# A change to a kernel

A Trainium2 kernel in raw Bass. Each change is traced through the code before it is run; then its result is given, and at the end why.

## The inputs

From the reference program:

~~~python
kernel_name = 'mk_gnn_preln_d2_gnn_r32_4d8591'
~~~

The reference program's inputs, by name, type and shape:

~~~text
x: float32 [50000, 128]
src: int32 [50000]
dst: int32 [50000]
edge_type_130: int32 [50000]
edge_weight: float32 [50000]
L0_gnn_W_in: float32 [128, 128]
L0_gnn_b_in: float32 [128]
L0_gnn_W1: float32 [128, 128]
L0_gnn_att1_src: float32 [4, 32]
L0_gnn_att1_dst: float32 [4, 32]
L0_gnn_bias1: float32 [128]
L0_gnn_W2: float32 [128, 128]
L0_gnn_att2_src: float32 [4, 32]
L0_gnn_att2_dst: float32 [4, 32]
L0_gnn_bias2: float32 [128]
L0_gnn_g1: float32 [128]
L0_gnn_be1: float32 [128]
L0_gnn_g2: float32 [128]
L0_gnn_be2: float32 [128]
L0_gnn_Wo1: float32 [128, 128]
L0_gnn_bo1: float32 [128]
L0_gnn_Wo2: float32 [128, 128]
L0_gnn_bo2: float32 [128]
L0_gnn_w_hop: float32 [128]
L0_gnn_W_out: float32 [128, 128]
L0_gnn_b_out: float32 [128]
L1_gnn_rel_emb: float32 [130, 128]
L1_gnn_neigh_w: float32 [128, 128]
L1_gnn_gamma: float32 [128]
L1_gnn_beta: float32 [128]
~~~

## The kernel

This version passes the check below. Parts that the changes do not touch are left out, as marked.

~~~python
from contextlib import ExitStack
import numpy as np
import concourse.bass as bass
from concourse import mybir
F32 = mybir.dt.float32
I32 = mybir.dt.int32
ALU = mybir.AluOpType
ACT = mybir.ActivationFunctionType
AX = mybir.AxisListType
N = 50000
C = 128
H = 4
D = C // H
A = 4
POOL_SETUP = 14
SL = 3
# ... lines 17 to 22 stand in the diff
GW = C + 2 * H
PW = C + 2 * H
HW = C + 1
CW = 3 * HW + 1
# ... lines 27 to 30 left out
ODE_STEPS = 4
DT = 1.0 / ODE_STEPS
class Steps:
    def __init__(self, eng, sem, i=None, per_iteration=0, base=0):
        self.eng, self.sem, self.i, self.per, self.base, self.n = eng, sem, i, per_iteration, base, 0
# ... lines 36 to 41 left out
    def wait(self):
        self.eng.wait_ge(self.sem, self.value())
# ... lines 44 to 46 left out
class Phase:
# ... lines 48 to 59 left out
    def sems(self, name, n=SL):
        return [self.sem(f"{name}{s}") for s in range(n)]
    def sb(self, name, shape, dt=F32):
        return self.stack.enter_context(self.nc.sbuf_tensor(f"{self.tag}_{name}", shape, dt))
    def sbs(self, name, shape, dt=F32, n=SL):
        return [self.sb(f"{name}{s}", shape, dt) for s in range(n)]
    def ps(self, name):
        return self.stack.enter_context(self.nc.psum_tensor(f"{self.tag}_{name}", [128, 512], F32))
    def pss(self, name, n=SL):
        return [self.ps(f"{name}{s}") for s in range(n)]
    def block(self):
        self.stack.callback(self.clear)
        return self.stack.enter_context(self.nc.Block())
class Pace:
    def __init__(self, eng, sem):
# ... lines 75 to 83 stand in the diff
def row(v):
    return v.rearrange("(a n) -> a n", a=1)
VECTORS = ("b_in", "g1", "be1", "g2", "be2", "bo1", "bo2", "gamma", "beta", "w_hop")
WEIGHTS = ("W_in", "Wo1", "Wo2", "W_out", "W1", "W2")
def setup(nc, t, d, r):
    with Phase(nc, "su") as ph:
# ... lines 90 to 93 left out
        zeroed = ph.sem("zeroed")
# ... lines 95 to 110 left out
        stored = ph.sem("stored")
        dsti = ph.sb("dsti", [128, EC], I32)
        dstf = ph.sb("dstf", [128, EC + 1])
        nd = ph.sb("nd", [128, 1], I32)
        isl = ph.sb("isl", [128, EC])
        ones_e = ph.sb("ones_e", [128, EC])
        real = ph.sb("real", [128, EC])
        sidf = ph.sb("sidf", [128, EC])
        sidx = ph.sb("sidx", [128, EC], I32)
# ... lines 120 to 125 stand in the diff
        half = ph.sb("half", [128, 4])
        asd = [ph.sb(f"asd{l}", [128, 2 * H]) for l in range(2)]
        raw = ph.sb("raw", [128, 6, 128])
# ... lines 129 to 150 left out
                                  d[k][h:h + 1, :].rearrange("a n -> n a")))
        @block.sync
        def _(sp):
# ... lines 154 to 160 stand in the diff
            for name, lo, w in (("pg", 0, PW), ("pc", PW, CW), ("p1", PW, HW + 1), ("p2", PW, HW + 1), ("pl", PW + CW, LW)):
                sp.dma_start(t[name][NULL:NULL + 1, :], nrow[:, lo:lo + w]).then_inc(stored, 16)
# ... lines 163 to 175 stand in the diff
            st.link(nc.gpsimd.memset(nrow[:, :], 0.0))
            nc.gpsimd.memset(nrow[:, C + H:PW], -BIG).then_inc(zeroed, 1)
            nc.gpsimd.memset(nrow[:, PW + CW + C:PW + CW + C + 1], 1.0).then_inc(zeroed, 1)
            st.link(nc.gpsimd.memset(r["ident"][:, :], 0.0))
            st.link(nc.gpsimd.affine_select(out=r["ident"][:, :], in_=r["ident"][:, :], compare_op=ALU.not_equal,
# ... lines 181 to 185 left out
            st.done(nc.gpsimd.iota(eidx[:, :], pattern=[[1, EC]], base=0, channel_multiplier=EC))
# ... lines 187 to 199 left out
        def _(pe):
            ident = r["ident"]
# ... lines 202 to 226 left out
            nc.tensor.matmul(pa[:, 0:128], wbt[:, :], r["Wa"][:, :], start=True, stop=True)
            nc.tensor.matmul(pa[:, 128:129], r["Wa"][:, :], r["bo2"][:, :], start=True, stop=True).then_inc(m_done, 1)
        @block.vector
        def _(dve):
# ... lines 231 to 253 left out
            v_.tensor_copy(dfb[:, 1, :], dstf[:, EC - 1:EC].broadcast_to([128, 128])).then_inc(ends_ready, 1)
# ... lines 255 to 270 left out
            v_.memset(u[:, :], float(1.0 / np.sqrt(np.float32(C)))).then_inc(uv_ready, 1)
# ... lines 272 to 285 left out
            for o, src, m in ((r["W_in"], raw[:, 0, :], 0), (r["Wa"], raw[:, 1, :], 1), (r["Wb"], raw[:, 2, :], 2),
                              (wbt, wt[:, 2, :], 2), (r["W_out"], raw[:, 3, :], 3)):
                v_.tensor_scalar(o[:, :], src, rn[:, m:m + 1], None, ALU.mult).then_inc(scaled, 1)
            dve.wait_ge(m_done, 1)
            st.link(v_.tensor_copy(r["WbWa"][:, :], pa[:, 0:128]))
            st.link(v_.tensor_copy(vec[:, :], pa[:, 128:129]))
            for k in range(2 * ODE_STEPS + 1):
                st.link(v_.scalar_tensor_tensor(r["tanh_bias"][:, k:k + 1], vec[:, :], k * DT / 2, r["bo1"][:, :],
# ... lines 294 to 313 stand in the diff
def over(v, n):
    return v.unsqueeze(3).broadcast_to(list(v.shape) + [n])
class Norms:
# ... lines 317 to 321 left out
    def measure(self, nc, st, pace, rows, s):
        for a in range(A):
            last = nc.vector.bn_stats(self.stats[:, s * A + a, :], rows[:, a, :])
# ... lines 325 to 330 left out
        v_ = nc.vector
# ... lines 332 to 355 left out
def node_in(nc, t, d, r):
    with Phase(nc, "ni") as ph:
# ... lines 358 to 368 left out
        stored = ph.sems("stored")
# ... lines 370 to 380 left out
        pt = ph.pss("pt")
# ... lines 382 to 385 left out
        def _(sp):
            def load_x(i, s):
                sp.dma_start(x[s][:, :, :].rearrange("p a c -> p (a c)"), node_rows(d["x"], i, s)).then_inc(x_in[s], 16)
            def load_idx(i, s):
                sp.dma_start(sidx[s][:, :], edge_columns(t["sidx"], i, s)).then_inc(idx_in[s], 16)
                sp.dma_start(eidx[s][:, :], edge_columns(t["eidx"], i, s)).then_inc(idx_in[s], 16)
            def store(i, s):
                sp.dma_start(node_rows(t["g"], i, s), g[s][:, :, :].rearrange("p a c -> p (a c)")).then_inc(stored[s], 16)
                sp.dma_start(node_rows(t["ed"], i, s), ed[s][:, :, :].rearrange("p a c -> p (a c)")).then_inc(stored[s], 16)
            def body(i):
                seen, used = value(sp, i + 1), value(sp, i * 64 + 64)
                if not isinstance(i, int):
                    before, was = sp.snap(i), sp.snap(i - 1)
                    for s in range(SL):
                        sp.wait_ge(g_ready[s], before)
# ... lines 401 to 422 left out
            def body(i):
                for s in range(SL):
                    pool.wait_ge(idx_in[s], i * 32 + 32)
                    pace.tick()
                    for a in range(A):
                        nc.gpsimd.indirect_dma_start(out=t["last_edge"], out_offset=at(sidx[s][:, a:a + 1]),
                                                     in_=eidx[s][:, a:a + 1], in_offset=None).then_inc(scattered[s], 16)
# ... lines 430 to 452 left out
        def _(pe):
            def body(i):
# ... lines 455 to 459 left out
                        last = nc.tensor.transpose(pt[s][:, a * 128:(a + 1) * 128], xn[s][:, a, :], r["ident"][:, :])
                    last.then_inc(turned[s], 1)
                for s in range(SL):
                    pe.wait_ge(relu_done[s], i + 1)
                    nc.tensor.matmul(pt[s][:, :], r["W_in"][:, :], xt[s][:, :], start=True, stop=True).then_inc(h_done[s], 1)
# ... lines 465 to 471 left out
        def _(act):
            def body(i):
                for s in range(SL):
                    act.wait_ge(turned[s], i + 1)
                    nc.scalar.activation(xt[s][:, :], pt[s][:, :], ACT.Relu).then_inc(relu_done[s], 1)
                for s in range(SL):
                    act.wait_ge(h_done[s], i + 1)
                    nc.scalar.activation(ht[s][:, :], pt[s][:, :], ACT.Gelu_apprx_tanh,
                                         bias=r["b_in"][:, 0:1]).then_inc(gelu_done[s], 1)
# ... lines 481 to 514 left out
def gat_edges(nc, t, d, r, tag, g_name, ed_name):
    with Phase(nc, tag) as ph:
# ... lines 517 to 523 left out
        stored = ph.sems("stored")
        srci = ph.sbs("srci", [128, A], I32)
        dsti = ph.sbs("dsti", [128, A], I32)
        rows = ph.sbs("rows", [128, A, GW])
# ... lines 528 to 530 left out
        arg = ph.sbs("arg", [128, 2, A, H])
# ... lines 532 to 538 left out
        def _(sp):
# ... lines 540 to 542 left out
            def store(i, s):
                sp.dma_start(edge_rows(t["pg"], i, s), out[s][:, :, :]).then_inc(stored[s], 16)
# ... lines 545 to 575 left out
            def body(i):
                for s in range(SL):
                    act.wait_ge(arg_ready[s], i + 1)
                    nc.scalar.activation(wts[s][:, :, :, :], arg[s][:, :, :, :], ACT.Exp).then_inc(exp_done[s], 1)
            rounds(act, body)
        @block.vector
        def _(dve):
            v_ = nc.vector
            before = out[SL - 1]
# ... lines 585 to 587 left out
            def body(i):
                st = Steps(dve, step, i, K)
                for s in range(SL):
# ... lines 591 to 616 left out
                    for a in range(A):
                        was = prev[:, 0:C] if a == 0 else o[:, a - 1, 0:C]
# ... lines 619 to 631 left out
def softmax_fix(nc, t, d, r, tag, name, heads, width):
    per = C // heads
    sums, tops = C, C + heads
    with Phase(nc, tag) as ph:
# ... lines 636 to 648 left out
        arg = ph.sb("arg", [128, heads, 128])
# ... lines 650 to 673 left out
                    last = nc.tensor.matmul(p[:, h * 128:(h + 1) * 128], mb[:, h, :], r["ident"][:, :], start=True, stop=True)
# ... lines 675 to 728 left out
    v_ = nc.vector
# ... lines 730 to 736 left out
    v_ = nc.vector
# ... lines 738 to 751 left out
def gat_nodes(nc, t, d, r, layer):
    own_rows, gain, shift = (("g", "g1", "be1"), ("g2", "g2", "be2"))[layer - 1]
    project_next = layer == 1
    with Phase(nc, f"gn{layer}") as ph:
# ... lines 756 to 768 left out
        stored = ph.sems("stored")
# ... lines 770 to 775 left out
        arg = ph.sbs("arg", [128, 2, A, H])
# ... lines 777 to 782 left out
        pt = ph.pss("pt")
# ... lines 784 to 789 left out
        def _(sp):
            def load_idx(i, s):
                sp.dma_start(idx[s][:, :], node_rows(t["last_edge"][0:NP, :], i, s)).then_inc(idx_in[s], 16)
            def load_own(i, s):
                sp.dma_start(own[s][:, :, :].rearrange("p a c -> p (a c)"), node_rows(t[own_rows], i, s)).then_inc(own_in[s], 16)
            def store(i, s):
                if project_next:
                    sp.dma_start(node_rows(t["g2"], i, s), g[s][:, :, :].rearrange("p a c -> p (a c)")).then_inc(stored[s], 16)
                    sp.dma_start(node_rows(t["ed2"], i, s), ed[s][:, :, :].rearrange("p a c -> p (a c)")).then_inc(stored[s], 16)
                else:
                    sp.dma_start(turned_rows(t["y0"], i, s), ht[s][:, :]).then_inc(stored[s], 16)
            result = g_ready if project_next else ht_ready
            def body(i):
# ... lines 803 to 806 left out
                if not isinstance(i, int):
                    before, was = sp.snap(i), sp.snap(i - 1)
                    for s in range(SL):
                        sp.wait_ge(result[s], before)
# ... lines 811 to 829 left out
            def body(i):
                for s in range(SL):
                    pool.wait_ge(idx_in[s], i * 16 + 16)
                    if not isinstance(i, int):
                        pool.wait_ge(mixed[s], i)
                    pace.tick()
                    gather_rows(nc, near[s], t["pg"][0:EP + 1, :], idx[s], near_in[s])
# ... lines 837 to 876 left out
                        last = nc.tensor.transpose(pt[s][:, a * 128:(a + 1) * 128], y[s][:, a, :], r["ident"][:, :])
# ... lines 878 to 887 left out
        def _(act):
            def body(i):
                for s in range(SL):
                    act.wait_ge(arg_ready[s], i + 1)
                    nc.scalar.activation(f[s][:, :, :, :], arg[s][:, :, :, :], ACT.Exp).then_inc(exp_done[s], 1)
# ... lines 893 to 895 left out
                for s in range(SL):
                    act.wait_ge(turned[s], i + 1)
                    if not isinstance(i, int) and not project_next:
                        act.wait_ge(stored[s], i * 16)
                    nc.scalar.activation(ht[s][:, :], pt[s][:, :], ACT.Identity, bias=r[shift][:, 0:1],
                                         scale=r[gain][:, 0:1]).then_inc(ht_ready[s], 1)
# ... lines 902 to 989 stand in the diff
            def look_up(i, e):
                s, a = e // A, e % A
                if a == 0:
                    pool.wait_ge(srci_in[s], i * 16 + 16)
                    if not isinstance(i, int):
                        pool.wait_ge(look_out[s], i * 16)
# ... lines 996 to 1126 stand in the diff
    stores = 1 if k == 3 else 2
    with Phase(nc, f"h{k}") as ph:
        idx_in = ph.sems("idx_in")
        rows_in = ph.sems("rows_in")
# ... lines 1131 to 1133 left out
        stored = ph.sems("stored")
        pool_pace = ph.sem("pool_pace")
        idx = ph.sbs("idx", [128, A], I32)
        rows = ph.sbs("rows", [128, A, width])
# ... lines 1138 to 1143 left out
        def _(sp):
            def load(i, s):
                sp.dma_start(idx[s][:, :], edge_columns(index, i, s)).then_inc(idx_in[s], 16)
            def store(i, s):
                lo = (k - 1) * HW
                if k < 3:
                    sp.dma_start(edge_rows(t[f"p{k}"], i, s), out[s][:, :, :]).then_inc(stored[s], 16)
                    sp.dma_start(edge_rows(t["pc"], i, s, lo, lo + HW), out[s][:, :, 0:HW]).then_inc(stored[s], 16)
                else:
                    sp.dma_start(edge_rows(t["pc"], i, s, lo, CW), out[s][:, :, :]).then_inc(stored[s], 16)
# ... lines 1154 to 1169 left out
            def body(i):
                for s in range(SL):
                    if not isinstance(i, int):
                        pool.wait_ge(row_ready[s], i)
                    pool.wait_ge(idx_in[s], i * 16 + 16)
                    pace.tick()
                    gather_rows(nc, rows[s], source, idx[s], rows_in[s])
            rounds(pool, body)
        @block.vector
        def _(dve):
# ... lines 1180 to 1182 left out
            def body(i):
                st = Steps(dve, step, i, K)
                for s in range(SL):
# ... lines 1186 to 1198 left out
                    for a in range(A):
                        was = prev[:, 0:HW] if a == 0 else o[:, a - 1, 0:HW]
# ... lines 1201 to 1209 left out
def hop_fix(nc, t, d, r, k):
    name, width = (("p1", HW + 1), ("p2", HW + 1), ("pc", CW))[k - 1]
    with Phase(nc, f"hf{k}") as ph:
# ... lines 1213 to 1221 left out
        def _(pe):
            nc.tensor.matmul(pc[:, 0:HW + 1], r["carry"][:, :], r["tail"][:, 0:HW + 1], start=True, stop=True).then_inc(summed, 1)
# ... lines 1224 to 1242 left out
def hop_nodes(nc, t, d, r):
    with Phase(nc, "hn") as ph:
# ... lines 1245 to 1270 left out
        arg = ph.sbs("arg", [128, A, 4])
# ... lines 1272 to 1278 left out
        pt = ph.pss("pt")
# ... lines 1280 to 1284 left out
        def _(sp):
# ... lines 1286 to 1295 left out
            def body(i, more=True):
                gathered, used = value(sp, i * 64 + 64), value(sp, i + 1)
                before, was = (0, 0) if isinstance(i, int) and i == 0 else (value(sp, i), value(sp, i - 1))
# ... lines 1299 to 1332 left out
            def body(i):
                for s in range(SL):
                    pool.wait_ge(idx_in[s], i * 16 + 16)
                    if not isinstance(i, int):
                        pool.wait_ge(weighted[s], i)
                    pace.tick()
                    gather_rows(nc, near[s], t["pc"][0:EP + 1, :], idx[s], near_in[s])
# ... lines 1340 to 1406 left out
                            last = nc.tensor.matmul(pt[s][:, a * 128:(a + 1) * 128], part[s][:, a, k, :], r["ident"][:, :],
                                                    start=(k == 0), stop=(k == 3))
# ... lines 1409 to 1442 left out
def relation_edges(nc, t, d, r):
    with Phase(nc, "re") as ph:
# ... lines 1445 to 1454 left out
        stored = ph.sems("stored")
        pool_pace = ph.sem("pool_pace")
        srci = ph.sbs("srci", [128, A], I32)
# ... lines 1458 to 1466 left out
        arg = ph.sbs("arg", [128, 2, A])
# ... lines 1468 to 1473 left out
        def _(sp):
# ... lines 1475 to 1482 left out
            def store(i, s):
                sp.dma_start(edge_rows(t["pl"], i, s), out[s][:, :, :]).then_inc(stored[s], 16)
# ... lines 1485 to 1500 left out
            def body(i):
                for s in range(SL):
                    if not isinstance(i, int):
                        pool.wait_ge(row_ready[s], i)
                    pool.wait_ge(idx_in[s], i * 32 + 32)
                    pace.tick()
                    gather_rows(nc, hs[s], t["h2"], srci[s], rows_in[s])
                    gather_rows(nc, hd[s], t["h2"], dsti[s], rows_in[s])
# ... lines 1509 to 1511 left out
            def body(i):
                for s in range(SL):
                    pe.wait_ge(hot_ready[s], i * 2 + 2)
                    for a in range(A):
                        o, c = pr[s][:, a * 128:(a + 1) * 128], slice(a * 128, (a + 1) * 128)
                        nc.tensor.matmul(o, hot_a[s][:, c], r["rel_a"][:, :], start=True, stop=False)
                        last = nc.tensor.matmul(o, hot_b[s][:, c], r["rel_b"][:, :], start=False, stop=True)
                    last.then_inc(rel_done[s], 1)
# ... lines 1520 to 1522 left out
            def body(i):
                for s in range(SL):
                    act.wait_ge(arg_ready[s], i + 1)
                    nc.scalar.activation(wts[s][:, :, :], arg[s][:, :, :], ACT.Exp).then_inc(exp_done[s], 1)
            rounds(act, body)
        @block.vector
        def _(dve):
# ... lines 1530 to 1533 left out
            def body(i):
# ... lines 1535 to 1540 left out
                for s in range(SL):
# ... lines 1542 to 1560 left out
                    for a in range(A):
                        was = prev[:, 0:C] if a == 0 else o[:, a - 1, 0:C]
# ... lines 1563 to 1571 left out
def norm_nodes(nc, t, d, r):
    with Phase(nc, "nn") as ph:
# ... lines 1574 to 1581 left out
        h_ready = ph.sems("h_ready")
        stored = ph.sems("stored")
# ... lines 1584 to 1587 left out
        end = ph.sem("end")
# ... lines 1589 to 1598 left out
        pt = ph.pss("pt")
# ... lines 1600 to 1603 left out
        def _(sp):
            def load(i, s):
                sp.dma_start(idx[s][:, :], node_rows(t["last_edge"][0:NP, :], i, s)).then_inc(idx_in[s], 16)
            def store(i, s):
                g = i * SL + s
                o = t["ht"][g] if isinstance(g, int) else t["ht"][bass.ds(g, 1)].rearrange("o p f -> (o p) f")
                sp.dma_start(o, ht[s][:, :]).then_inc(stored[s], 16)
# ... lines 1611 to 1628 left out
            def body(i):
                for s in range(SL):
                    pool.wait_ge(idx_in[s], i * 16 + 16)
                    if not isinstance(i, int):
                        pool.wait_ge(turned[s], i)
                    pace.tick()
                    gather_rows(nc, near[s], t["pl"][0:EP + 1, :], idx[s], near_in[s])
# ... lines 1636 to 1639 left out
        def _(dve):
            pace = Pace(dve, dve_pace)
            v_ = nc.vector
            def body(i):
# ... lines 1644 to 1649 left out
                for s in range(SL):
                    dve.wait_ge(h_ready[s], i + 1)
# ... lines 1652 to 1670 left out
        def _(pe):
            def body(i):
# ... lines 1673 to 1677 left out
                        last = nc.tensor.transpose(pt[s][:, a * 128:(a + 1) * 128], near[s][:, a, 0:C], r["ident"][:, :])
                    last.then_inc(turned[s], 1)
                for s in range(SL):
                    pe.wait_ge(nt_ready[s], i + 1)
                    if not isinstance(i, int):
                        pe.wait_ge(h_ready[s], i)
# ... lines 1684 to 1686 left out
        def _(act):
            def body(i):
                for s in range(SL):
                    act.wait_ge(turned[s], i + 1)
                    nc.scalar.activation(nt[s][:, :], pt[s][:, :], ACT.Copy).then_inc(nt_ready[s], 1)
                for s in range(SL):
                    act.wait_ge(h_done[s], i + 1)
                    if not isinstance(i, int):
                        act.wait_ge(stored[s], i * 16)
                        act.wait_ge(stats_done[s], i)
                    nc.scalar.activation(ht[s][:, :], po[s][:, :], ACT.Copy).then_inc(h_ready[s], 1)
            rounds(act, body)
def out_nodes(nc, t, d, r, out):
    with Phase(nc, "on") as ph:
# ... lines 1701 to 1705 left out
        stored = ph.sems("stored")
# ... lines 1707 to 1710 left out
        pt = ph.pss("pt")
        block = ph.block()
        @block.sync
        def _(sp):
# ... lines 1715 to 1718 left out
            def load_x(i, s):
                sp.dma_start(x1[s][:, :], node_rows(t["x1"], i, s)).then_inc(x_in[s], 16)
# ... lines 1721 to 1731 left out
        def _(act):
            def body(i):
# ... lines 1734 to 1739 left out
                for s in range(SL):
                    act.wait_ge(o_ready[s], i + 1)
                    act.dma_start(node_rows(out, i, s), o[s][:, :]).then_inc(stored[s], 16)
# ... lines 1743 to 1747 left out
            def body(i):
                for s in range(SL):
                    pe.wait_ge(tanh_done[s], i + 1)
                    if not isinstance(i, int):
                        pe.wait_ge(o_ready[s], i)
                    for a in range(A):
                        last = nc.tensor.transpose(pt[s][:, a * 128:(a + 1) * 128], th[s][:, a * 128:(a + 1) * 128], r["ident"][:, :])
                    last.then_inc(turned[s], 1)
            rounds(pe, body)
        @block.vector
        def _(dve):
            def body(i):
                for s in range(SL):
                    dve.wait_ge(turned[s], i + 1)
                    dve.wait_ge(x_in[s], i * 16 + 16)
                    if not isinstance(i, int):
                        dve.wait_ge(stored[s], i * 16)
                    nc.vector.tensor_tensor(o[s][:, :], pt[s][:, :], x1[s][:, :], ALU.add).then_inc(o_ready[s], 1)
            rounds(dve, body)
def build(nc, d, out, upto=99):
    t = {}
    def dram(name, shape, dt=F32):
        t[name] = nc.dram_tensor(f"w_{name}", shape, dt, kind="Internal").ap()
    dram("g", (NP, GW))
    dram("ed", (NP, H))
    dram("g2", (NP, GW))
    dram("ed2", (NP, H))
    dram("pg", (EP + 129, PW))
    dram("p1", (EP + 129, HW + 1))
# ... lines 1777 to 1789 stand in the diff
        r = {}
        def keep(name, shape, dt=F32):
            r[name] = stack.enter_context(nc.sbuf_tensor(f"r_{name}", shape, dt))
        for k in ("ident", "W_in", "Wa", "Wb", "WbWa", "W_out", "neigh_w", "rel_a", "carry", "carry_mask"):
# ... lines 1794 to 1796 left out
        for k in ("pid", "low", "spare", "dfirst", "fix_get", "fix_put"):
            keep(k, [128, 1], I32)
# ... lines 1799 to 1850 left out
NAMES = {"L0_gnn_W_in": "W_in", "L0_gnn_b_in": "b_in", "L0_gnn_W1": "W1", "L0_gnn_att1_src": "att1_src",
# ... lines 1852 to 1854 left out
         "L0_gnn_bo2": "bo2", "L0_gnn_w_hop": "w_hop", "L0_gnn_W_out": "W_out", "L0_gnn_b_out": "b_out",
         "L1_gnn_rel_emb": "rel_emb", "L1_gnn_neigh_w": "neigh_w", "L1_gnn_gamma": "gamma", "L1_gnn_beta": "beta"}
def lay_out(inputs):
# ... lines 1858 to 1865 stand in the diff
    return arrays
def kernel(**inputs):
    import concourse.bacc as _bacc
# ... lines 1869 to 1873 left out
    out = nc.dram_tensor("out_0", (NP, C), F32, kind="ExternalOutput").ap()
# ... lines 1875 to 1877 left out
~~~

## The check

Each version is built for the chip and then run in the instruction-level simulator with its race detector on. The run must end, and the outputs must be finite and agree with the reference within bounds. A version can fail by a data race, a semaphore race, a deadlock, NaN or inf, wrong values, a read of memory that it has not written, or a refusal by the build. The simulator fills memory that was never written with NaN and refuses most reads of bytes that still belong to an earlier tile.

## Change 1, to the kernel above

~~~diff
--- before.py
+++ after.py
@@ -17,6 +17,8 @@
 G = 512
 IT = 33
 NP = IT * SL * G
+OSL = 4
+OIT = 25
 EC = IT * SL * A
 EP = 128 * EC
 NULL = EP
@@ -75,9 +77,9 @@
         self.eng, self.sem = eng, sem
     def tick(self):
         self.eng.sem_inc(self.sem, 1)
-def rounds(eng, body):
+def rounds(eng, body, turns=IT):
     body(0)
-    with eng.Fori(1, IT) as i:
+    with eng.Fori(1, turns) as i:
         body(i)
 def col(v):
     return v.rearrange("(p a) -> p a", a=1)
@@ -120,6 +122,7 @@
         eidx = ph.sb("eidx", [128, EC], I32)
         nulli = ph.sb("nulli", [128, EC], I32)
         nrow = ph.sb("nrow", [1, PW + CW + LW])
+        zeros = ph.sb("zeros", [128, G])
         ut = ph.sb("ut", [128, 128])
         lt = ph.sb("lt", [128, 128])
         ones = ph.sb("ones", [128, 128])
@@ -154,7 +157,7 @@
             sp.dma_start(dsti[:, :], d["dst"]).then_inc(dst_in, 16)
             sp.wait_ge(nd_set, 1)
             sp.dma_start(nd[0:127, :], d["dst"][1:128, 0:1]).then_inc(next_in, 16)
-            sp.wait_ge(zeroed, 7)
+            sp.wait_ge(zeroed, 8)
             for o, i_ in loads:
                 sp.dma_start(o, i_).then_inc(loaded, 16)
             sp.dma_start(t["last_edge"][0:NP, :].rearrange("(p e) a -> p (e a)", p=128), nulli[:, :]).then_inc(stored, 16)
@@ -163,13 +166,15 @@
             sp.wait_ge(flags_ready, 1)
             sp.dma_start(t["sidx"], sidx[:, :]).then_inc(stored, 16)
             sp.dma_start(t["eidx"], eidx[:, :]).then_inc(stored, 16)
-            sp.wait_ge(stored, 16 * 8)
+            sp.dma_start(t["y0"][IT * SL], zeros[:, :]).then_inc(stored, 16)
+            sp.wait_ge(stored, 16 * 9)
         @block.gpsimd
         def _(pool):
             st = Steps(pool, pool_step)
             nc.gpsimd.memset(nd[:, :], -1).then_inc(nd_set, 1)
             nc.gpsimd.memset(asd[0][:, :], 0.0).then_inc(zeroed, 1)
             nc.gpsimd.memset(asd[1][:, :], 0.0).then_inc(zeroed, 1)
+            nc.gpsimd.memset(zeros[:, :], 0.0).then_inc(zeroed, 1)
             nc.gpsimd.memset(r["bias1_all"][:, :], 0.0).then_inc(zeroed, 1)
             nc.gpsimd.memset(r["bias2_all"][:, :], 0.0).then_inc(zeroed, 1)
             nc.gpsimd.memset(nulli[:, :], NULL).then_inc(zeroed, 1)
@@ -294,20 +299,20 @@
                                                 ALU.mult, ALU.add))
 def value(eng, v):
     return v if isinstance(v, int) else eng.snap(v)
-def node_rows(ap, i, s):
+def node_rows(ap, i, s, slots=SL):
     v = ap.rearrange("(g p a) c -> g p (a c)", p=128, a=A)
-    g = i * SL + s
+    g = i * slots + s
     return v[g] if isinstance(g, int) else v[bass.ds(g, 1)].rearrange("o p f -> (o p) f")
-def edge_columns(ap, i, s):
-    j = (i * SL + s) * A
+def edge_columns(ap, i, s, slots=SL):
+    j = (i * slots + s) * A
     return ap[:, j:j + A] if isinstance(j, int) else ap[:, bass.ds(j, A)]
 def edge_rows(ap, i, s, lo=0, hi=None):
     v = ap[0:EP, :].rearrange("(p j) c -> p j c", p=128)
     hi = ap.shape[1] if hi is None else hi
     j = (i * SL + s) * A
     return v[:, j:j + A, lo:hi] if isinstance(j, int) else v[:, bass.ds(j, A), lo:hi]
-def turned_rows(ap, i, s):
-    g = i * SL + s
+def turned_rows(ap, i, s, slots=SL):
+    g = i * slots + s
     return ap[g] if isinstance(g, int) else ap[bass.ds(g, 1)].rearrange("o p f -> (o p) f")
 def at(ap):
     return bass.IndirectOffsetOnAxis(ap=ap, axis=0)
@@ -902,88 +907,102 @@
             rounds(act, body)
 def ode_nodes(nc, t, d, r):
     with Phase(nc, "od") as ph:
-        y0_in = ph.sems("y0_in")
-        srci_in = ph.sems("srci_in")
-        look_in = ph.sems("look_in")
-        look_out = ph.sems("look_out")
-        y0b_ready = ph.sems("y0b_ready")
-        mm_done = ph.sems("mm_done")
-        z0_ready = ph.sems("z0_ready")
-        t_ready = ph.sems("t_ready")
-        z_ready = ph.sems("z_ready")
-        tt_ready = ph.sems("tt_ready")
-        ut_ready = ph.sems("ut_ready")
-        v_ready = ph.sems("v_ready")
-        u_ready = ph.sems("u_ready")
-        y_ready = ph.sems("y_ready")
-        back = ph.sems("back")
-        h_part = ph.sems("h_part")
-        h_ready = ph.sems("h_ready")
-        stored = ph.sems("stored")
+        y0_in = ph.sems("y0_in", OSL)
+        srci_in = ph.sems("srci_in", OSL)
+        look_in = ph.sems("look_in", OSL)
+        look_out = ph.sems("look_out", OSL)
+        y0b_ready = ph.sems("y0b_ready", OSL)
+        mm_done = ph.sems("mm_done", OSL)
+        z0_ready = ph.sems("z0_ready", OSL)
+        t_ready = ph.sems("t_ready", OSL)
+        z_ready = ph.sems("z_ready", OSL)
+        tt_ready = ph.sems("tt_ready", OSL)
+        ut_ready = ph.sems("ut_ready", OSL)
+        v_ready = ph.sems("v_ready", OSL)
+        u_ready = ph.sems("u_ready", OSL)
+        y_ready = ph.sems("y_ready", OSL)
+        back = ph.sems("back", OSL)
+        h_part = ph.sems("h_part", OSL)
+        h_ready = ph.sems("h_ready", OSL)
+        stored = ph.sems("stored", OSL)
         pool_pace = ph.sem("pool_pace")
-        srci = ph.sbs("srci", [128, A], I32)
-        look = ph.sbs("look", [128, A], I32)
-        y0 = ph.sbs("y0", [128, G])
-        y0b = ph.sbs("y0b", [128, G])
-        z0 = ph.sbs("z0", [128, G])
-        zs = ph.sbs("zs", [128, G])
-        z = ph.sbs("z", [128, G])
-        tk = [ph.sbs(f"t{k + 1}_", [128, G]) for k in range(4)]
-        tt = ph.sbs("tt", [128, G])
-        ut = ph.sbs("ut", [128, G])
-        v = ph.sbs("v", [128, G])
-        u = ph.sbs("u", [128, G])
-        yt = ph.sbs("yt", [128, G])
-        h = ph.sbs("h", [128, A, HW])
-        pz = ph.pss("pz")
-        pt = ph.pss("pt")
+        srci = ph.sbs("srci", [128, A], I32, OSL)
+        look = ph.sbs("look", [128, A], I32, OSL)
+        y0 = ph.sbs("y0", [128, G], n=OSL)
+        y0b = ph.sbs("y0b", [128, G], n=OSL)
+        z0 = ph.sbs("z0", [128, G], n=OSL)
+        zs = ph.sbs("zs", [128, G], n=OSL)
+        z = ph.sbs("z", [128, G], n=OSL)
+        tk = [ph.sbs(f"t{k + 1}_", [128, G], n=OSL) for k in range(4)]
+        tt = ph.sbs("tt", [128, G], n=OSL)
+        ut = ph.sbs("ut", [128, G], n=OSL)
+        v = ph.sbs("v", [128, G], n=OSL)
+        u = ph.sbs("u", [128, G], n=OSL)
+        yt = ph.sbs("yt", [128, G], n=OSL)
+        h = ph.sbs("h", [128, A, HW], n=OSL)
+        pz = ph.pss("pz", OSL)
+        pt = ph.pss("pt", 2)
         pw = ph.pss("pw", 2)
         block = ph.block()
         MM = 4 * ODE_STEPS + 1
         TT = 4 * ODE_STEPS
         ZZ = 4 * ODE_STEPS - 1
-        BEATS = MM + SL - 1
+        def place(i, beat, s):
+            if beat >= s:
+                return i, beat - s
+            return None if isinstance(i, int) and i == 0 else (i - 1, beat - s + MM)
+        def beats(eng, stage):
+            def body(i):
+                for beat in range(MM):
+                    for s in range(OSL):
+                        stage(i, beat, s)
+            rounds(eng, body, OIT)
+            for beat in range(OSL - 1):
+                for s in range(beat + 1, OSL):
+                    stage(OIT, beat, s)
         @block.sync
         def _(sp):
             def load_y0(i, s):
-                sp.dma_start(y0[s][:, :], turned_rows(t["y0"], i, s)).then_inc(y0_in[s], 16)
+                sp.dma_start(y0[s][:, :], turned_rows(t["y0"], i, s, OSL)).then_inc(y0_in[s], 16)
             def load_srci(i, s):
-                sp.dma_start(srci[s][:, :], edge_columns(d["src"], i, s)).then_inc(srci_in[s], 16)
+                sp.dma_start(srci[s][:, :], edge_columns(d["src"], i, s, OSL)).then_inc(srci_in[s], 16)
             def store_look(i, s):
-                sp.dma_start(edge_columns(t["src_edge"], i, s), look[s][:, :]).then_inc(look_out[s], 16)
+                sp.dma_start(edge_columns(t["src_edge"], i, s, OSL), look[s][:, :]).then_inc(look_out[s], 16)
             def store(i, s):
-                sp.dma_start(node_rows(t["h"], i, s), h[s][:, :, :].rearrange("p a c -> p (a c)")).then_inc(stored[s], 16)
+                sp.dma_start(node_rows(t["h"], i, s, OSL), h[s][:, :, :].rearrange("p a c -> p (a c)")).then_inc(stored[s], 16)
             def body(i):
                 turn, product, looked = value(sp, i + 1), value(sp, i * MM + 1), value(sp, i * 64 + 64)
-                for s in range(SL):
+                for s in range(OSL):
                     sp.wait_ge(y0b_ready[s], turn)
                     sp.wait_ge(mm_done[s], product)
                     load_y0(i + 1, s)
                 if not isinstance(i, int):
                     before, was = sp.snap(i), sp.snap(i - 1)
-                    for s in range(SL):
+                    for s in range(OSL):
                         sp.wait_ge(h_ready[s], before)
                         store(was, s)
-                for s in range(SL):
+                for s in range(OSL):
                     sp.wait_ge(look_in[s], looked)
                     store_look(i, s)
                     load_srci(i + 1, s)
-            for s in range(SL):
+            for s in range(OSL):
                 load_y0(0, s)
                 load_srci(0, s)
             body(0)
-            with sp.Fori(1, IT - 1) as i:
+            with sp.Fori(1, OIT - 1) as i:
                 body(i)
-            for s in range(SL):
-                sp.wait_ge(look_in[s], IT * 64)
-                store_look(IT - 1, s)
-            for i in (IT - 2, IT - 1):
-                for s in range(SL):
-                    sp.wait_ge(h_ready[s], i + 1)
-                    store(i, s)
-            for s in range(SL):
-                sp.wait_ge(look_out[s], IT * 16)
-                sp.wait_ge(stored[s], IT * 16)
+            for s in range(OSL):
+                sp.wait_ge(h_ready[s], OIT - 1)
+                store(OIT - 2, s)
+            for s in range(OSL):
+                sp.wait_ge(look_in[s], OIT * 64)
+                store_look(OIT - 1, s)
+            for s in range(OSL):
+                sp.wait_ge(h_ready[s], OIT)
+                store(OIT - 1, s)
+            for s in range(OSL):
+                sp.wait_ge(look_out[s], OIT * 16)
+                sp.wait_ge(stored[s], OIT * 16)
         @block.gpsimd
         def _(pool):
             pace = Pace(pool, pool_pace)
@@ -996,131 +1015,130 @@
                     pace.tick()
                 nc.gpsimd.indirect_dma_start(out=look[s][:, a:a + 1], out_offset=None, in_=t["last_edge"][0:NP, :],
                                              in_offset=at(srci[s][:, a:a + 1])).then_inc(look_in[s], 16)
-            def body(i):
-                for beat in range(BEATS):
-                    for s in range(SL):
-                        n, k = divmod(beat - s, 4)
-                        if k == 0 and 0 < n < ODE_STEPS:
-                            pool.wait_ge(u_ready[s], i * ODE_STEPS + n)
-                            pool.wait_ge(t_ready[s], i * TT + 4 * n + 1)
-                            nc.gpsimd.tensor_tensor(out=ut[s][:, :], in0=u[s][:, :], in1=tk[0][s][:, :],
-                                                    op=ALU.add).then_inc(ut_ready[s], 1)
-                        if k == 2 and 0 <= n < ODE_STEPS:
-                            pool.wait_ge(t_ready[s], i * TT + 4 * n + 3)
-                            nc.gpsimd.tensor_tensor(out=tt[s][:, :], in0=tk[1][s][:, :], in1=tk[2][s][:, :],
-                                                    op=ALU.add).then_inc(tt_ready[s], 1)
-                    if 1 <= beat <= SL * A:
-                        look_up(i, beat - 1)
-            rounds(pool, body)
+            def stage(i, beat, s):
+                if place(i, beat, s):
+                    turn, q = place(i, beat, s)
+                    n, k = divmod(q, 4)
+                    if k == 0 and 0 < n < ODE_STEPS:
+                        pool.wait_ge(u_ready[s], turn * ODE_STEPS + n)
+                        pool.wait_ge(t_ready[s], turn * TT + q + 1)
+                        nc.gpsimd.tensor_tensor(out=ut[s][:, :], in0=u[s][:, :], in1=tk[0][s][:, :],
+                                                op=ALU.add).then_inc(ut_ready[s], 1)
+                    if k == 2:
+                        pool.wait_ge(t_ready[s], turn * TT + q + 1)
+                        nc.gpsimd.tensor_tensor(out=tt[s][:, :], in0=tk[1][s][:, :], in1=tk[2][s][:, :],
+                                                op=ALU.add).then_inc(tt_ready[s], 1)
+                if s == OSL - 1 and 1 <= beat <= OSL * A and not (isinstance(i, int) and i == OIT):
+                    look_up(i, beat - 1)
+            beats(pool, stage)
         @block.vector
         def _(dve):
             v_ = nc.vector
-            def body(i):
-                def arg(s, n, k):
-                    q = 4 * n + k
-                    dve.wait_ge(mm_done[s], i * MM + q + 1)
-                    if q == 1:
-                        dve.wait_ge(z0_ready[s], i + 1)
-                    first = z0[s] if k == 0 or n == 0 else zs[s]
-                    v_.scalar_tensor_tensor((zs if k == 0 else z)[s][:, :], pz[s][:, :], (DT / 6, DT / 2, DT / 2, DT)[k],
-                                            first[:, :], ALU.mult, ALU.add).then_inc(z_ready[s], 1)
-                def middle(s, n):
-                    dve.wait_ge(tt_ready[s], i * ODE_STEPS + n + 1)
-                    if n > 0:
-                        dve.wait_ge(ut_ready[s], i * (ODE_STEPS - 1) + n)
-                    before = tk[0][s] if n == 0 else ut[s]
-                    v_.scalar_tensor_tensor(v[s][:, :], tt[s][:, :], 2.0, before[:, :], ALU.mult, ALU.add).then_inc(v_ready[s], 1)
-                def total(s, n):
-                    dve.wait_ge(t_ready[s], i * TT + 4 * n + 4)
-                    dve.wait_ge(v_ready[s], i * ODE_STEPS + n + 1)
-                    v_.tensor_tensor(u[s][:, :], v[s][:, :], tk[3][s][:, :], ALU.add).then_inc(u_ready[s], 1)
-                def end(s):
-                    dve.wait_ge(mm_done[s], i * MM + MM)
-                    v_.scalar_tensor_tensor(yt[s][:, :], pz[s][:, :], DT / 6, y0b[s][:, :],
-                                            ALU.mult, ALU.add).then_inc(y_ready[s], 1)
-                for beat in range(BEATS):
-                    for s in range(SL):
-                        n, k = divmod(beat - s, 4)
-                        if 0 < beat - s < TT:
-                            arg(s, n, k)
-                            if k == 3:
-                                middle(s, n)
-                        if beat - s == TT:
-                            end(s)
-                        p, was = (s - 1, beat - s + 1) if s > 0 else (SL - 1, beat - SL)
-                        if 0 <= was < TT and was % 4 == 3:
-                            total(p, was // 4)
-            rounds(dve, body)
+            def arg(turn, s, q):
+                n, k = divmod(q, 4)
+                dve.wait_ge(mm_done[s], turn * MM + q + 1)
+                if q == 1:
+                    dve.wait_ge(z0_ready[s], turn + 1)
+                first = z0[s] if k == 0 or n == 0 else zs[s]
+                v_.scalar_tensor_tensor((zs if k == 0 else z)[s][:, :], pz[s][:, :], (DT / 6, DT / 2, DT / 2, DT)[k],
+                                        first[:, :], ALU.mult, ALU.add).then_inc(z_ready[s], 1)
+            def middle(turn, s, n):
+                dve.wait_ge(tt_ready[s], turn * ODE_STEPS + n + 1)
+                if n > 0:
+                    dve.wait_ge(ut_ready[s], turn * (ODE_STEPS - 1) + n)
+                before = tk[0][s] if n == 0 else ut[s]
+                v_.scalar_tensor_tensor(v[s][:, :], tt[s][:, :], 2.0, before[:, :], ALU.mult, ALU.add).then_inc(v_ready[s], 1)
+            def total(turn, s, n):
+                dve.wait_ge(t_ready[s], turn * TT + 4 * n + 4)
+                dve.wait_ge(v_ready[s], turn * ODE_STEPS + n + 1)
+                v_.tensor_tensor(u[s][:, :], v[s][:, :], tk[3][s][:, :], ALU.add).then_inc(u_ready[s], 1)
+            def end(turn, s):
+                dve.wait_ge(mm_done[s], turn * MM + MM)
+                v_.scalar_tensor_tensor(yt[s][:, :], pz[s][:, :], DT / 6, y0b[s][:, :],
+                                        ALU.mult, ALU.add).then_inc(y_ready[s], 1)
+            def stage(i, beat, s):
+                now = place(i, beat, s)
+                if now and 0 < now[1] < TT:
+                    arg(now[0], s, now[1])
+                    if now[1] % 4 == 3:
+                        middle(now[0], s, now[1] // 4)
+                elif now and now[1] == TT:
+                    end(now[0], s)
+                p = (s - 1) % OSL
+                then = place(i, beat if s > 0 else beat - 1, p)
+                if then and then[1] % 4 == 3:
+                    total(then[0], p, then[1] // 4)
+            beats(dve, stage)
         @block.tensor
         def _(pe):
             def turn_back(s, turns):
                 pe.wait_ge(y_ready[s], turns)
-                for a in range(A):
-                    nc.tensor.transpose(pt[s][:, a * 128:(a + 1) * 128], yt[s][:, a * 128:(a + 1) * 128], r["ident"][:, :])
                 if s > 1:
                     pe.wait_ge(h_ready[s - 2], turns)
+                for a in range(A):
+                    nc.tensor.transpose(pt[s % 2][:, a * 128:(a + 1) * 128], yt[s][:, a * 128:(a + 1) * 128], r["ident"][:, :])
                 for a in range(A):
                     last = nc.tensor.matmul(pw[s % 2][:, a:a + 1], yt[s][:, a * 128:(a + 1) * 128], r["w_hop"][:, :],
                                             start=True, stop=True)
                 last.then_inc(back[s], 1)
-            def body(i):
-                def product(s, w, src):
-                    nc.tensor.matmul(pz[s][:, :], r[w][:, :], src[s][:, :], start=True, stop=True).then_inc(mm_done[s], 1)
-                for beat in range(BEATS):
-                    for s in range(SL):
-                        q = beat - s
-                        n, k = divmod(q, 4)
-                        if q == 0:
-                            pe.wait_ge(y0_in[s], i * 16 + 16)
-                            if not isinstance(i, int):
-                                pe.wait_ge(y_ready[s], i)
-                            product(s, "Wa", y0)
-                            if not isinstance(i, int):
-                                turn_back(s, i)
-                        elif q == 1:
-                            pe.wait_ge(t_ready[s], i * TT + 1)
-                            pe.wait_ge(z0_ready[s], i + 1)
-                            product(s, "WbWa", tk[0])
-                        elif 0 < q < MM:
-                            if k == 0:
-                                pe.wait_ge(u_ready[s], i * ODE_STEPS + n)
-                            else:
-                                pe.wait_ge(t_ready[s], i * TT + q)
-                            pe.wait_ge(z_ready[s], i * ZZ + q - 1)
-                            product(s, "WbWa" if q < TT else "Wb", u if k == 0 else tk[k - 1])
-            rounds(pe, body)
-            for s in range(SL):
-                turn_back(s, IT)
+            def product(s, w, src):
+                nc.tensor.matmul(pz[s][:, :], r[w][:, :], src[s][:, :], start=True, stop=True).then_inc(mm_done[s], 1)
+            def stage(i, beat, s):
+                if not place(i, beat, s):
+                    return
+                turn, q = place(i, beat, s)
+                if q == 0:
+                    pe.wait_ge(y0_in[s], i * 16 + 16)
+                    if not isinstance(i, int):
+                        pe.wait_ge(y_ready[s], i)
+                    product(s, "Wa", y0)
+                    if not isinstance(i, int):
+                        turn_back(s, i)
+                elif q == 1:
+                    pe.wait_ge(t_ready[s], turn * TT + 1)
+                    pe.wait_ge(z0_ready[s], turn + 1)
+                    product(s, "WbWa", tk[0])
+                else:
+                    n, k = divmod(q, 4)
+                    if k == 0:
+                        pe.wait_ge(u_ready[s], turn * ODE_STEPS + n)
+                    else:
+                        pe.wait_ge(t_ready[s], turn * TT + q)
+                    pe.wait_ge(z_ready[s], turn * ZZ + q - 1)
+                    product(s, "WbWa" if q < TT else "Wb", u if k == 0 else tk[k - 1])
+            beats(pe, stage)
+            for s in range(OSL):
+                turn_back(s, OIT)
         @block.scalar
         def _(act):
             def rows(s, turns):
                 act.wait_ge(back[s], turns)
-                nc.scalar.activation(h[s][:, :, 0:C], pt[s][:, :].rearrange("p (a c) -> p a c", a=A),
+                nc.scalar.activation(h[s][:, :, 0:C], pt[s % 2][:, :].rearrange("p (a c) -> p a c", a=A),
                                      ACT.Copy).then_inc(h_part[s], 1)
                 act.wait_ge(h_part[s], turns)
                 nc.scalar.activation(h[s][:, :, C], pw[s % 2][:, 0:A], ACT.Copy).then_inc(h_ready[s], 1)
-            def body(i):
-                for beat in range(TT + SL - 1):
-                    for s in range(SL):
-                        q = beat - s
-                        n, k = divmod(q, 4)
-                        if q == 0:
-                            act.wait_ge(mm_done[s], i * MM + 1)
-                            nc.scalar.activation(tk[0][s][:, :], pz[s][:, :], ACT.Tanh, bias=r["tanh_bias"][:, 0:1]).then_inc(t_ready[s], 1)
-                            nc.scalar.activation(z0[s][:, :], pz[s][:, :], ACT.Copy).then_inc(z0_ready[s], 1)
-                            nc.scalar.activation(y0b[s][:, :], y0[s][:, :], ACT.Identity, bias=r["bo2"][:, 0:1]).then_inc(y0b_ready[s], 1)
-                            if not isinstance(i, int):
-                                rows(s, i)
-                        elif 0 < q < TT:
-                            if q == TT - 1 and not isinstance(i, int):
-                                act.wait_ge(stored[s], i * 16)
-                            act.wait_ge(z_ready[s], i * ZZ + q)
-                            b = 2 * n + (0, 1, 1, 2)[k]
-                            nc.scalar.activation(tk[k][s][:, :], (zs if k == 0 else z)[s][:, :], ACT.Tanh,
-                                                 bias=r["tanh_bias"][:, b:b + 1]).then_inc(t_ready[s], 1)
-            rounds(act, body)
-            for s in range(SL):
-                rows(s, IT)
+            def stage(i, beat, s):
+                if not place(i, beat, s):
+                    return
+                turn, q = place(i, beat, s)
+                if q == 0:
+                    act.wait_ge(mm_done[s], i * MM + 1)
+                    nc.scalar.activation(tk[0][s][:, :], pz[s][:, :], ACT.Tanh, bias=r["tanh_bias"][:, 0:1]).then_inc(t_ready[s], 1)
+                    nc.scalar.activation(z0[s][:, :], pz[s][:, :], ACT.Copy).then_inc(z0_ready[s], 1)
+                    nc.scalar.activation(y0b[s][:, :], y0[s][:, :], ACT.Identity, bias=r["bo2"][:, 0:1]).then_inc(y0b_ready[s], 1)
+                    if not isinstance(i, int):
+                        rows(s, i)
+                elif q < TT:
+                    if q == TT // 2 and not isinstance(i, int):
+                        act.wait_ge(stored[s], i * 16)
+                    act.wait_ge(z_ready[s], turn * ZZ + q)
+                    n, k = divmod(q, 4)
+                    b = 2 * n + (0, 1, 1, 2)[k]
+                    nc.scalar.activation(tk[k][s][:, :], (zs if k == 0 else z)[s][:, :], ACT.Tanh,
+                                         bias=r["tanh_bias"][:, b:b + 1]).then_inc(t_ready[s], 1)
+            beats(act, stage)
+            for s in range(OSL):
+                rows(s, OIT)
 def hop_edges(nc, t, d, r, k):
     source, index, width = ((t["h"], d["src"], HW), (t["p1"][0:EP + 1, :], t["src_edge"], HW + 1),
                             (t["p2"][0:EP + 1, :], t["src_edge"], HW + 1))[k - 1]
@@ -1777,13 +1795,13 @@
     dram("p2", (EP + 129, HW + 1))
     dram("pc", (EP + 129, CW))
     dram("pl", (EP + 129, LW))
-    dram("h", (NP, HW))
+    dram("h", (OIT * OSL * G, HW))
     dram("x1", (NP, C))
     dram("h2", (NP, C))
     dram("ht", (IT * SL, 128, G))
-    dram("y0", (IT * SL, 128, G))
+    dram("y0", (OIT * OSL, 128, G))
     dram("last_edge", (NP + EP, 1), I32)
-    dram("src_edge", (128, EC), I32)
+    dram("src_edge", (128, OIT * OSL * A), I32)
     dram("sidx", (128, EC), I32)
     dram("eidx", (128, EC), I32)
     with ExitStack() as stack, nc.allow_non_contiguous_dma(reason="one word for each partition"):
@@ -1858,8 +1876,9 @@
     def edges(name, fill):
         return np.concatenate([np.asarray(inputs[name]), np.full(EP - N, fill, np.int32)]).reshape(128, EC)
     x = np.asarray(inputs["x"])
+    more = np.full((128, OIT * OSL * A - EC), N, np.int32)
     arrays = {"x": np.concatenate([x, np.zeros((NP - N, C), x.dtype)]),
-              "src": edges("src", N), "dst": edges("dst", N)}
+              "src": np.concatenate([edges("src", N), more], axis=1), "dst": edges("dst", N)}
     arrays["rel_t"] = np.ascontiguousarray(edges("edge_type_130", 0).T)
     for name, short in NAMES.items():
         arrays[short] = np.ascontiguousarray(inputs[name])
~~~

### Trace

1. The hunks, in order.
- `OSL = 4`, `OIT = 25`: constants for the ode phase.
- `rounds` takes `turns=IT`.
- Setup: new `zeros` [128, 512], one more memset on `zeroed` (wait 7 to 8), a new DMA to `t["y0"][IT * SL]`, `stored` wait 8 to 9.
- `node_rows`, `edge_columns`, `turned_rows`: a `slots` argument.
- `ode_nodes`: every semaphore list and SBUF list becomes four deep; `pz` 4 banks, `pt` 2, `pw` 2; `place` and `beats` carry a turn's late beats into the next turn; Pool, DVE, PE and Act bodies are rewritten as `stage`; the SP tail is reordered.
- DRAM `h`, `y0`, `src_edge` grow to 100 groups; host `src` gains columns filled with N.

2. Shapes. NP = 33·3·512 = 50688, which is 99 groups; 25·4 = 100 groups. `h` has 51200 rows, so `node_rows(t["h"], 24, 3, OSL)` is group 99 of 100. `src` is 396 + 4 = 400 columns, and the last slice starts at 99·4 = 396. The filler index 50000 lies inside `last_edge[0:NP]`. All accesses stay in range.

3. Who writes group 99 of `y0`? The earlier phase stores 33·3 groups, 0 to 98. `sp.dma_start(t["y0"][IT * SL], zeros[:, :])` writes 99, after `sp.wait_ge(zeroed, 8)`. Increments on `zeroed` that are printed: asd ×2, zeros, bias ×2, nulli, nrow ×2 = 8. `stored`: nulli 1, null rows 5, sidx, eidx, y0 = 9. Both counts match. Waits on `zeroed` in left-out lines cannot be checked.

4. Space. PSUM: 4 + 2 + 2 = 8 banks, the same total as 3 + 3 + 2. SBUF per slot: 14 tiles of 2048 bytes, `h` 2064, two index tiles of 16, giving 30768; four slots give 123072 bytes per partition. The Trainium skill (SBUF) gives about 208 KiB usable; the persistent `r` total is not fully printed, but the margin is large. Semaphores: 18·4 + 1 = 73 plus hidden ones, against the 256 on the core, of which some are reserved.

5. Does sharing `pt` between slots s and s−2 race? In `turn_back`, `pe.wait_ge(h_ready[s - 2], turns)` now stands before the transposes, so slot 2 writes `pt[0]` after Act has read slot 0's rows. For slot 0 of turn i against slot 2 of turn i−1: PE waits `y_ready[0]` ≥ i, which follows `mm_done` for q = 16 of turn i−1, which follows `t_ready[0]` of q = 15, issued on Act at beat 15 after slot 2's `rows` at beat 2. Act is strict FIFO, and the completion chain runs through the dependent tanh, matmul and add. This is ordered.

6. Does the h buffer hold? `rows(s, i)` runs at beat s of turn i; `store(i-1)` reads it in SP `body(i)`. Act waits `stored[s] >= i * 16` at q = 8 of turn i, before the overwrite in turn i+1. In turn 24 that needs 24 stores; SP's loop covers bodies 0 to 23, thus stores 0 to 22, and its tail first does `wait_ge(h_ready[s], OIT - 1)` and `store(OIT - 2, s)`, the 24th. That closes without waiting on any later look-up.

7. Look-ups: `1 <= beat <= OSL * A` is beats 1 to 16, and MM = 17 gives beats 0 to 16, so all 16 gathers are issued each turn; 4·16 = 64 per slot matches `looked`. The tail skips them with `i == OIT`.

8. `place` in the first trips. i = 0, beat 0: slot 0 gives (0, 0), others None. Beat 16: slot 3 gives (0, 13). At i = 1, beat 0, slot 3 gives (0, 14); beat 2 gives (0, 16); beat 3 gives (1, 0). Every slot sees q = 0 to 16 once per turn, with three late steps for slot 3 carried into the following turn.

9. The tail. `for beat in range(OSL - 1): for s in range(beat + 1, OSL)` visits (0,1), (0,2), (0,3), (1,2), (1,3), (2,3). With i = 25, `place` gives turn 24: slot 1 q 16; slot 2 q 15, 16; slot 3 q 14, 15, 16. For PE, Act and Pool, whose work (Pool's look-ups apart, which the tail skips) belongs to the slot visited, nothing is missing.

10. Is that also so for DVE? Its `stage` does a second job for the neighbour: `p = (s - 1) % OSL` and `then = place(i, beat if s > 0 else beat - 1, p)`, calling `total` when q % 4 is 3. So slot 3's total is issued only from a visit with s = 0, one beat later. Slot 3's q = 15 falls at beat 18 of its turn, which is beat 1 of the next; its total is due at beat 2 with s = 0. For i = 1 that is `place(1, 1, 3)` = (0, 15): total(0, 3, 3) is issued. For i = 24 it is (23, 15).

11. The last turn: the total for (24, slot 3, n = 3) needs the visit i = 25, beat 2, s = 0. The tail at beat 2 visits s = 3 only. The check of the six visits: (0,1) gives p = 0, place(25, 0, 0) = (25, 0), no total; (0,2) gives p = 1, q 16, none; (0,3) gives p = 2, (24, 15), total for slot 2; (1,2) gives p = 1, (25, 0), none; (1,3) gives p = 2, q 16, none; (2,3) gives p = 2, (25, 0), none. Slot 3 never appears as p. Slots 0 and 1 get their last totals in turn 24's main beats 15 and 16 (s = 1 and s = 2).

12. Who waits for it? `u_ready[3]` is incremented only in `total`: turns 0 to 23 give 96, and turn 24 gives q = 3, 7, 11 at s = 0 beats 7, 11, 15, thus 99. PE at tail (2, 3) has turn 24, q = 16, n = 4, k = 0, so `pe.wait_ge(u_ready[s], turn * ODE_STEPS + n)` asks for 100. It is never met.

13. What follows: PE stops before `turn_back`. DVE's `end(24, 3)` waits `mm_done[3]` ≥ 425, which stays at 424. Act stops in `rows` on `back[0]` ≥ 25, and SP waits on `h_ready[0]` ≥ 25. No other engine supplies the missing increment, so this holds on every schedule.

14. Weighing. The shared `pt`, the stores, the look-ups and the padding close. The omitted slot-3 total in the drain is certain, and no earlier fault was found in printed lines. Forecast: the run hangs in the ode phase's tail with PE waiting for `u_ready[3]` at 100 while it stands at 99.

Verdict before the run: it deadlocks (chance of passing: 3 in 100).

### Result

The version deadlocked.

~~~text
DeadlockException: Deadlock detected!
simulate(): machine quiescent with 14 timeline(s) still parked — deadlock:
  The program has branches, so an instruction said to be still to come may never run.
  Core 0: PE is stuck at I-5976 (EventSemaphore, just before kernel.py:1085): od_u_ready3 (Sem151) is 99 and must be >= 100. Everything found on this core that adds to it has run; DVE I-5384 (TensorTensor, kernel.py:1054) is the last in program order.
  Core 0: PL is stuck at I-6393 (
~~~

## Trying a fix

Steps 10 to 12 found this fault: PE asks `od_u_ready3` for 100 and it holds 99, since the drain of `beats` never visits the DVE duty for slot 3. The repair must issue that one `total` before `end(24, 3)`; visiting s = 0 would start turn 25 on PE.

~~~diff
--- before.py
+++ after.py
@@ -1059,4 +1059,6 @@
             def stage(i, beat, s):
                 now = place(i, beat, s)
+                if isinstance(i, int) and i == OIT and beat == OSL - 2 and s == OSL - 1:
+                    total(OIT - 1, s, ODE_STEPS - 1)
                 if now and 0 < now[1] < TT:
                     arg(now[0], s, now[1])
~~~

At tail visit (2, 3) DVE now issues `total(24, 3, 3)` ahead of `end`. Its waits, `t_ready[3]` at 400 and `v_ready[3]` at 100, are fed by work of visit (1, 3), and it lifts `u_ready[3]` to 100 without depending on PE's last product. No tile or semaphore is added. The remaining risk is a fault in `turn_back`, the last stores or later phases that the hang hid. Chance of passing: 88 in 100.

The patched version passed the check.

The run confirms that one extra `total` at drain visit (2, 3) lets the program end with values within bounds; it was not run on a chip. The patch cures the fault: it supplies the missing increment, adds no wait to any other engine and gives up no part of the four-slot schedule. Its condition is written with `OIT` and `OSL`, and its call with `OIT` and `ODE_STEPS`. The last slot's q = `TT - 1` falls at drain beat `OSL - 3`, or at beat 16 of the last turn when `OSL` is 2, so its total is due at drain beat `OSL - 2` whatever the step count. `beats` is another place to mend, if `place` also refused turn `OIT`.

## Why change 1 failed

The deciding rule comes from the code: a `wait_ge` for at least a count cannot pass when the increments that the program issues add up to less than that count. The Trainium skill (Debugging Trainium Hangs) names unsatisfiable semaphore waits as a cause of hangs, so a chip would hang too (not run). Before the change, DVE ran all `MM + SL - 1` = 19 beats inside each turn, and slot 2's last total fell at beat 18, s = 0.

The trace in hindsight. The forecast of a deadlock was right. Steps 11 and 12 decided it, by listing the six drain visits and counting the increments. Recounted and holding: 123072 bytes for four slots, 73 printed semaphores, and `mm_done[3]` at 424 against 425. The result settles the engine and the semaphore; it does not settle why Pool is parked, and step 13 does not name Pool. Step 3 left open unseen waits on `zeroed`, and step 4 the hidden part of the space total; that the patched version passed speaks for both.

To carry over. When a software pipeline's drain is trimmed to the slots that still have work, check each engine for work done on a neighbouring slot's behalf, and recount the last semaphore value it must deliver.
